# A change to a kernel

A Trainium2 kernel in raw Bass. Each change is traced through the code before it is run; then its result is given, and at the end why.

## The inputs

From the reference program:

~~~python
kernel_name = 'mk_seq_preln_d2_jaxref_r4_9aa738'
~~~

The reference program's inputs, by name, type and shape:

~~~text
L0_attn_x: float32 [4, 512, 512]
L0_attn_W_qkv: float32 [1536, 512]
L0_attn_W_o: float32 [512, 512]
L0_ffn_w1: float32 [1365, 512]
L0_ffn_w3: float32 [1365, 512]
L0_ffn_w2: float32 [512, 1365]
L1_attn_W_xproj: float32 [160, 512]
L1_attn_W_dt: float32 [512, 128]
L1_attn_b_dt: float32 [512]
L1_attn_A_log: float32 [512, 16]
L1_attn_D_param: float32 [512]
L1_ffn_ln1_w: float32 [512]
L1_ffn_ln2_w: float32 [512]
L1_ffn_kv_d_w: float32 [512, 128]
L1_ffn_q_d_w: float32 [512, 128]
L1_ffn_k_u_w: float32 [128, 256]
L1_ffn_v_u_w: float32 [128, 512]
L1_ffn_q_u_w: float32 [128, 256]
L1_ffn_rope_k_w: float32 [512, 256]
L1_ffn_rope_q_w: float32 [128, 256]
L1_ffn_o_w: float32 [512, 512]
L1_ffn_sh_gate: float32 [512, 256]
L1_ffn_sh_up: float32 [512, 256]
L1_ffn_sh_down: float32 [256, 512]
L1_ffn_r_gate: float32 [7, 512, 256]
L1_ffn_r_up: float32 [7, 512, 256]
L1_ffn_r_down: float32 [7, 256, 512]
L1_ffn_router_w: float32 [512, 7]
L1_ffn_router_b: float32 [7]
~~~

## The kernel

This version passes the check below. Parts that the changes do not touch are left out, as marked.

~~~python
from contextlib import ExitStack
import numpy as np
import concourse.bass as bass
from concourse import mybir
F32 = mybir.dt.float32
F32R = mybir.dt.float32r
BF16 = mybir.dt.bfloat16
U32 = mybir.dt.uint32
I32 = mybir.dt.int32
ALU = mybir.AluOpType
ACT = mybir.ActivationFunctionType
AX = mybir.AxisListType
P = 128
B, T, C = 4, 512, 512
# ... lines 15 to 21 left out
NM = -(-HID // P)
# ... lines 23 to 31 left out
TSIZE = 2 * NK * P + C
# ... lines 33 to 51 left out
def stack_of(h, j):
    r = NT + 2 * h + j
    return divmod(r, NT) if r < NG * NT else None
def d_transposes():
    for i in range(NT):
        yield ("stack", 1, 0, i), ("dve", "act")[i % 2]
    for u in range(NU + 2):
        h, i = divmod(u, NT)
# ... lines 60 to 82 left out
def build(nc, x_in, pack_in, packb_in, wqkv_in, tern_in, exp_in, tern_q, xg, yg, out):
    KB = 1024
# ... lines 85 to 90 left out
    def at(name, shape, dtype, reg, off=0):
        return nc.alloc_sbuf_tensor_at(name, shape, dtype, offset=offs[reg] + off)
# ... lines 93 to 95 left out
    region("tern", 3 * TSIZE * 4)
# ... lines 97 to 105 left out
    tern = at("tern", [P, 3, TSIZE], F32R, "tern")
# ... lines 107 to 110 left out
    VA = at("VA", [P, NT, NP, 3, HD], F32, "tern")
# ... lines 112 to 148 left out
    GEQ = small("GEQ", [P, NT, 8])
    SLM = small("SLM", [P, 2, NT, 8])
    SLF = small("SLF", [P, 2, NT])
    IDX = small("IDX", [P, 2, NT], U32)
    EBC = small("EBC", [P, OVER, NR])
    EBF = small("EBF", [P, OVER])
    EBI = small("EBI", [P, OVER], I32)
    ONES = at("ONES", [P, P], F32, "ones")
    XNT = at("XNT", [P, NK, T], F32, "arena", 16 * KB)
    QN = at("QN", [P, NT, 32, HD], F32, "arena")
    QKS = at("QKS", [P, 2, 2 * GH, T], F32R, "arena", 24 * KB)
    STK = at("STK", [P, 4, 2 * GH, 4, HD], F32R, "arena", 40 * KB)
    QT = at("QT", [P, NK, T], F32, "arena", 24 * KB)
    KT = at("KT", [P, NK, T], F32, "arena", 32 * KB)
    PT = at("PT", [P, 2, 2, 3 * T], F32, "arena", 40 * KB)
    RA = at("RA", [P, T], F32, "arena", 64 * KB)
    TD = at("TD", [P, T], F32, "arena", 0)
    RDEN = at("RDEN", [P, 16], F32, "arena", 2 * KB)
    AOD = at("AOD", [P, NT, C], F32, "tern")
    AOT = at("AOT", [P, NK, T], F32, "arena", 16 * KB)
    M1 = at("M1", [P, 32, HD], F32, "arena", 48 * KB)
    M2 = at("M2", [P, 32, HD], F32, "arena", 52 * KB)
    SQ = at("SQ", [P, 32, HD], F32, "arena", 56 * KB)
    KVD = at("KVD", [P, T], F32, "tern", 8 * KB)
    QD = at("QD", [P, T], F32, "tern", 10 * KB)
    PD = at("PD", [P, 3, T], F32, "arena", 48 * KB)
    PTD = at("PTD", [P, 3, T], F32, "arena", 54 * KB)
    XNH = at("XNH", [P, NK, T], F32R, "arena")
    XNL = at("XNL", [P, NK, T], F32R, "arena", 8 * KB)
    BTH = at("BTH", [P, 2, T], F32, "arena", 16 * KB)
    BG1 = at("BG1", [P, 2, T], F32, "arena", 20 * KB)
    BG = at("BG", [P, 2, T], F32, "arena", 24 * KB)
    BGH = at("BGH", [P, 2, T], F32R, "arena", 28 * KB)
    BGL = at("BGL", [P, 2, T], F32R, "arena", 32 * KB)
    DL = at("DL", [P, NK, T], F32, "arena")
    U = at("U", [P, NK, T], F32, "arena", 8 * KB)
    DA = at("DA", [P, 2, 2, T], F32, "arena", 24 * KB)
    HS = at("HS", [P, 2, 2, T], F32, "arena", 32 * KB)
    Y = at("Y", [P, NK, T], F32, "arena", 40 * KB)
    DR = at("DR", [P, T], F32, "arena", 48 * KB)
    HC = at("HC", [P, 2, 2, T], F32, "tern")
    R1 = at("R1", [96, T], F32, "tern", 8 * KB)
    BCS = at("BCS", [96, T], BF16, "tern", 10 * KB)
# ... lines 192 to 197 stand in the diff
    ETH = at("ETH", [P, 2, T], F32, "arena", 4 * KB)
    EG1 = at("EG1", [P, 2, T], F32, "arena", 36 * KB)
    ETHF = at("ETHF", [P, 2, T], F32, "arena", 50 * KB)
    EGF = at("EGF", [P, 2, T], F32, "arena", 54 * KB)
    XS = at("XS", [P, NT, C], F32, "v1")
    XB = at("XB", [P, 2, C], F32, "keep", 16 * KB)
    XBT = at("XBT", [P, 2, NK, P], F32, "keep", 20 * KB)
    HB = at("HB", [P, 2, EI], F32, "arena", 50 * KB)
    HBT = at("HBT", [P, 2, 2, P], F32, "arena", 52 * KB)
    ETB = at("ETB", [P, 2, EI], F32, "arena", 54 * KB)
    EGB = at("EGB", [P, 2, EI], F32, "arena", 56 * KB)
    YB = at("YB", [P, 2, C], F32, "arena", 60 * KB)
    GR = (at("GR0", [P, 4, C], F32, "keep", 16 * KB), at("GR1", [P, 2, C], F32, "keep", 24 * KB),
          at("GR2", [P, 2, C], F32, "arena", 60 * KB))
    WF = at("WF", [P, 4, ESIZE], F32, "arena")
    RAW = at("RAW", [P, 2, TSIZE], F32, "ring", 2 * ESIZE * 4)
    LT = at("LT", [P, 2, TSIZE], F32, "keep", 8 * KB)
    assert offs["arena"] + 66 * KB <= 229344, offs["arena"] + 66 * KB - 229344
    def cst(name):
        a, b = PACK[name]
        return pack[:, a:b]
    wo = cst("wo").rearrange("p (k n) -> p k n", k=NK)
    wo1 = cst("wo1").rearrange("p (k n) -> p k n", k=NK)
    wx = cst("wx").rearrange("p (k n) -> p k n", k=NK)
    wbc = cst("wbc").rearrange("p (k n) -> p k n", k=NK)
    wdt = cst("wdt")
    wkvd = cst("wkvd").rearrange("p (k n) -> p k n", k=NK)
    wqd = cst("wqd").rearrange("p (k n) -> p k n", k=NK)
    wq, wk, wv = cst("wq"), cst("wk"), cst("wv")
    wkr = cst("wkr").rearrange("p (k n) -> p k n", k=NK)
    wr = cst("wr").rearrange("p (k n) -> p k n", k=NK)
    ident = cst("ident")
    cos_a = cst("cos").rearrange("p (i d) -> p i d", i=NT)
    sin_a = cst("sin").rearrange("p (i d) -> p i d", i=NT)
    cos_d = cst("cosd").rearrange("p (i s d) -> p i s d", i=NT, s=2)
    sin_d = cst("sind").rearrange("p (i s d) -> p i s d", i=NT, s=2)
    sel = packb[0:96, 0:NS * P].rearrange("p (r n) -> p r n", n=P)
    identb, mask_q, lower, onesb = (packb[:, NS * P + n * P:NS * P + (n + 1) * P] for n in range(4))
    wqkv = ring[:, 0:2, :].rearrange("p s n -> p (s n)").rearrange("p (k n) -> p k n", k=NK)
    x_rows = x_in.rearrange("(b i p) c -> b p i c", b=B + 1, p=P)
    out_rows = out.rearrange("(b i p) c -> b p i c", b=B, p=P)
    A_PLACE = {0: (0, 0), 1: (1, 512), 3: (1, 896), 2: (2, 1024)}
    A_UNIT = [(0, 0, 512), (1, 512, 512), (2, 1024, 256)]
    with ExitStack() as ctx:
        ps = ctx.enter_context(nc.psum_tensor("ps", [P, 8, 512], F32))
        sems = []
        def sem(name):
            s = ctx.enter_context(nc.semaphore(name))
            sems.append(s.num)
            return s
# ... lines 248 to 296 left out
        a_exp = sem("a_exp")
        a_pv = sem("a_pv")
        a_sel = sem("a_sel")
        a_recip = sem("a_recip")
        ones_a = sem("ones_a")
        thr_sum = sem("thr_sum")
        recip_done = sem("recip_done")
        a_head = sem("a_head")
        d_scores = sem("d_scores")
        d_max = sem("d_max")
        d_exp = sem("d_exp")
        d_pv = sem("d_pv")
        d_head = sem("d_head")
        proj_done = sem("proj_done")
        b_h1 = sem("b_h1")
        b_h3 = sem("b_h3")
        b_tanh = sem("b_tanh")
        b_g1 = sem("b_g1")
        b_g = sem("b_g")
        b_hi = sem("b_hi")
        b_lo = sem("b_lo")
        b_down = sem("b_down")
        c_dr = sem("c_dr")
        c_drs = sem("c_drs")
        c_bc = sem("c_bc")
        c_split = sem("c_split")
        c_z = sem("c_z")
        c_abs = sem("c_abs")
        c_exp = sem("c_exp")
        c_ln = sem("c_ln")
        c_rb = sem("c_rb")
        c_bt = sem("c_bt")
        c_bt_out = sem("c_bt_out")
        c_delta = sem("c_delta")
        c_u = sem("c_u")
        c_ut = sem("c_ut")
        c_ut_out = sem("c_ut_out")
        c_ut_first = sem("c_ut_first")
        c_zero = sem("c_zero")
        c_ub = sem("c_ub")
        c_b = sem("c_b")
        c_rowC = sem("c_rowC")
        c_da = sem("c_da")
# ... lines 340 to 345 stand in the diff
        e_zb = sem("e_zb")
        e_sig = sem("e_sig")
        e_step = sem("e_step")
        e_gate = sem("e_gate")
        e_up = sem("e_up")
        e_tanh = sem("e_tanh")
        e_g1 = sem("e_g1")
        e_ge = sem("e_ge")
        e_down = sem("e_down")
        e_acc = sem("e_acc")
        e_comb = sem("e_comb")
        r_mask = sem("r_mask")
        r_count = sem("r_count")
        r_step = sem("r_step")
        r_idx = sem("r_idx")
        r_over = sem("r_over")
        m_x = sem("m_x")
        m_xt = sem("m_xt")
        m_g = sem("m_g")
        m_tanh = sem("m_tanh")
        m_eg = sem("m_eg")
        m_h = sem("m_h")
        m_t = sem("m_t")
        m_ht = sem("m_ht")
        m_d = sem("m_d")
        m_y = sem("m_y")
        assert max(sems) - min(sems) == len(sems) - 1
        HIGH = (slice(0, 2), slice(0, 4, 2))
        LOW = (slice(2, 4), slice(1, 4, 2))
        def stack_parts(g, i, z):
            st = STK[:, i].rearrange("p (s h) a d -> p s h a d", s=2)[:, z]
            qn = QN[:, i].rearrange("p (s h) (o d) -> p s h o d", s=2, o=1)[:, z, GH * g:GH * (g + 1)]
            return st, qn.to_broadcast([P, GH, 2, HD])
        def tile(i):
            return slice(i * P, (i + 1) * P)
        def t_bank(pe, key):
            if T_BEFORE[key]:
                t_emptied(pe, T_BEFORE[key])
            return T_BANK[key]
        def t_emptied(eng, key):
            eng.wait_ge(t_free[T_ENGINE[key]], T_COUNT[key])
        def pe_norm(pe, k, i):
            pe.wait_ge(n_xn, 4 * k + i + 1)
# ... lines 389 to 480 left out
        def heads_of(p):
            g, o = divmod(p, 2)
# ... lines 483 to 510 left out
        def pe_B(pe, experts):
# ... lines 512 to 520 left out
            def up(m):
# ... lines 522 to 527 left out
                for n in range(2):
                    if m >= 2:
                        pe.wait_ge(b_g if n else b_g1, m - 1)
                    for k in range(NK):
                        for a in range(2):
                            w = (n * NK + k) * P
                            last = pe.matmul(ps[:, h_bank(m) + n], tern[:, m % 3, w:w + P], parts[a][:, k],
                                             start=(k + a == 0), stop=(k == NK - 1 and a == 1))
                    last.then_inc(b_h3 if n else b_h1, 1)
            def down(m):
                pe.wait_ge(b_hi, m + 1)
                pe.wait_ge(b_lo, m + 1)
                for i in range(NT):
                    for a in range(2):
                        last = pe.matmul(ps[:, 4 + i], (BGH, BGL)[a][:, m % 2, tile(i)],
                                         tern[:, m % 3, 2 * NK * P:TSIZE],
# ... lines 544 to 553 left out
        def pe_C_prep(pe, experts):
            def low_rank(h):
                half = slice(2 * P * h, 2 * P * (h + 1))
                for k in range(NK):
                    last = pe.matmul(ps[:, 5, half], wx[:, k], XNT[:, k, half], start=(k == 0), stop=(k == NK - 1),
                                     skip_group_check=True)
                last.then_inc(c_dr, 1)
            def expert(n, k0, k1):
                if experts:
                    pe_E_part(pe, 1, n, k0, k1)
            pe.wait_ge(b_g, NM)
            expert(0, 0, NK)
            pe_norm(pe, 2, 0)
            expert(1, 0, 1)
            pe_norm(pe, 2, 1)
            expert(1, 1, 2)
            t_emptied(pe, ("norm", 2, 1))
            pe.wait_ge(x_added, NT + 2)
            low_rank(0)
            pe_norm(pe, 2, 2)
            pe_norm(pe, 2, 3)
            expert(1, 2, 3)
            t_emptied(pe, ("norm", 2, 3))
            pe.wait_ge(c_drs, 1)
            low_rank(1)
            expert(1, 3, NK)
            pe.wait_ge(x_added, 2 * NT)
            pe.wait_ge(c_drs, 2)
            for j in range(NK):
                pe.matmul(ps[:, z_bank(j)], wdt[:, tile(j)], DR[:], start=True, stop=True).then_inc(c_z, 1)
            for k in range(NK):
                last = pe.matmul(ps[0:96, 7], wbc[:, k], XNT[:, k], start=(k == 0), stop=(k == NK - 1))
            last.then_inc(c_bc, 1)
            for j in range(NK):
                pe.wait_ge(c_u, j + 1)
                for i in range(NT):
                    last = pe.transpose(ps[:, z_bank(j), tile(i)], U[:, j, tile(i)], ident)
                last.then_inc(c_ut, 1)
                if j == 1:
                    pe.wait_ge(c_rb, 1)
                    for i in range(NT):
                        last = pe.transpose(ps[:, 5, i * 32:(i + 1) * 32], RB[0:32, tile(i)], ident[0:32, 0:32])
                    last.then_inc(c_bt, 1)
        def pe_C_row(pe, n):
            if n == 0:
                pe.wait_ge(c_split, 6)
# ... lines 600 to 605 stand in the diff
        def pe_C_b(pe, u):
            n, q = divmod(u, 2)
            pe.wait_ge(c_ub, NT * (n + 2) if u else NT)
            if u == 0:
                pe.wait_ge(c_ut_first, 2)
            elif u > 1:
                pe.wait_ge(c_scan, u - 1)
            for jj in range(2):
                for i in range(NT):
                    last = pe.transpose(ps[:, 2 * q + jj, tile(i)], ub(n, i)[:, tile(2 * q + jj)], ident)
            last.then_inc(c_b, 1)
        def pe_C_out(pe, experts):
            pe.wait_ge(c_yt, NK)
            for i in range(NT):
                bank = t_bank(pe, ("y", i))
                for j in range(NK):
                    last = pe.transpose(ps[:, bank, tile(j)], Y[:, j, tile(i)], ident)
                last.then_inc(t_full, 1)
            if experts:
                pe.wait_ge(c_hc, 2 * NS)
                pe.wait_ge(m_y, NB)
                pe.wait_ge(m_ht, NB)
                pe_E_down(pe, 0)
            for i in range(NT):
                pe_norm(pe, 3, i)
                if experts and i != 2:
                    pe_E_down(pe, i + 1 if i < 2 else i)
        def pe_D(pe, experts):
            t_emptied(pe, ("norm", 3, NT - 1))
            for n, w in enumerate((wkvd, wqd)):
                for k in range(NK):
                    last = pe.matmul(ps[:, 2 + n], w[:, k], XNT[:, k], start=(k == 0), stop=(k == NK - 1))
                last.then_inc(lat_done, 1)
            pe.wait_ge(lat_copied, 2)
            if experts:
                pe.wait_ge(e_acc, NT)
            for i in range(NT):
                if i >= 2:
                    pe.wait_ge(rope_parts, 3 * NT + 3 * (i - 1))
                    pe.wait_ge(p_copied, i - 1)
                    pe.wait_ge(v_copied, NT + i - 1)
                b0 = 2 + 3 * (i % 2)
                pe.matmul(ps[:, b0], QD[:, tile(i)], wq, start=True, stop=True)
# ... lines 649 to 660 left out
            for u in range(NU + 4):
                if u < NU:
                    h, i = divmod(u, NT)
                    g, hh = divmod(h, GH)
# ... lines 665 to 683 left out
                if u >= 4:
                    v = u - 4
                    h, i = divmod(v, NT)
# ... lines 687 to 696 left out
        def copy_p(eng, copy, v):
# ... lines 698 to 702 left out
            copy(PTD[:, v % 3, 0:n], ps[:, T_BANK[key], 0:n]).then_inc(t_free[T_ENGINE[key]], 1)
# ... lines 704 to 792 left out
                    pe.wait_ge(e_ge, 2)
                if b >= 2:
                    pe.wait_ge(m_ht, b - 1)
            for k in range(k0, k1):
                last = pe.matmul(ps[:, g_bank(b)], XBT[:, b % 2, k], weights(b)[:, k * C:(k + 1) * C],
                                 start=(k == 0), stop=(k == NK - 1), skip_group_check=True)
            if k1 == NK:
                last.then_inc(m_g, 1)
        def pe_block_t(pe, b):
            pe.wait_ge(m_h, b + 1)
            for m in range(2):
                last = pe.transpose(ps[:, g_bank(b), tile(m)], HB[:, b % 2, tile(m)], ident)
            last.then_inc(m_t, 1)
        def pe_block_down(pe, b):
            pe.wait_ge(m_ht, b + 1)
            pe.wait_ge(dn_loaded[b % w_slots()], 16 * (b // w_slots() + 1))
            if crowded[0]:
                pe.wait_ge(m_xt, min(b + 3, NB))
                if b:
                    pe.wait_ge(m_y, b)
            elif b < 2:
                pe.wait_ge(e_acc, NT)
            else:
                pe.wait_ge(m_y, b - 1)
            for m in range(2):
                c = GU + m * C
                last = pe.matmul(ps[:, d_bank(b)], HBT[:, b % 2, m], weights(b)[:, c:c + C],
                                 start=(m == 0), stop=(m == 1))
            last.then_inc(m_d, 1)
        def pe_scan(pe, experts):
            if not experts:
                pe.wait_ge(masks_loaded, 16)
            pe_C_b(pe, 0)
            if experts:
                pe.wait_ge(e_ge, 2)
            pe_C_b(pe, 1)
            pe_C_row(pe, 0)
            for n in range(NS):
                up = experts and 0 <= n - 1 < NB
                down = experts and 0 <= n - 2 < NB
                if up:
                    pe_block_up(pe, n - 1, 0, 2)
                if experts and n < NB:
                    pe_block_x(pe, n)
                if n + 1 < NS:
                    pe_C_b(pe, 2 * n + 2)
                if n:
                    pe_C_row(pe, n)
                if up:
                    pe_block_up(pe, n - 1, 2, 3)
                if down:
                    pe_block_t(pe, n - 2)
                if up:
                    pe_block_up(pe, n - 1, 3, NK)
                if down:
                    pe_block_down(pe, n - 2)
                if n + 1 < NS:
                    pe_C_b(pe, 2 * n + 3)
        def pe_experts(pe):
            pe_logits(pe)
            pe_E_part(pe, 0, 0, 0, NK)
            pe_counts(pe)
            pe_E_part(pe, 0, 1, 0, NK)
            pe_E_part(pe, 1, 0, 0, NK)
            pe_E_part(pe, 1, 1, 0, NK)
            for i in range(NT):
                pe_E_down(pe, i)
            pe_block_x(pe, 0)
            for b in range(NB + 1):
                if b + 1 < NB:
                    pe_block_x(pe, b + 1)
                if b < NB:
                    pe_block_up(pe, b, 0, 2)
                if b:
                    pe_block_t(pe, b - 1)
                if b < NB:
                    pe_block_up(pe, b, 2, NK)
                if b:
                    pe_block_down(pe, b - 1)
        def v_stats(v, k, i, src):
            v.bn_stats(ST6[:, i], src).then_inc(n_stats, 1)
            v.wait_ge(n_stats, 4 * k + i + 1)
            v.bn_aggr(MV[:, i], ST6[:, i]).then_inc(n_aggr, 1)
        def v_normalize(v, k, i):
            v.wait_ge(n_rstd, 4 * k + i + 1)
            v.wait_ge(n_aggr, 4 * k + i + 1)
            n = T_INDEX["norm", k, i]
            if k == 4:
                v.wait_ge(d_pv, NU)
                v.scalar_tensor_tensor(XS[:, i], ACC[:, i], RS[:, i, 1:2], cst("ln2row"), ALU.mult,
                                       ALU.mult).then_inc(n_xn, 1)
                v.wait_ge(n_xn, 4 * k + i + 1)
                v.tensor_tensor(ACC[:, i], ACC[:, i], X[:, i], ALU.add).then_inc(y_base, 1)
                return
# ... lines 887 to 892 left out
        def v_evac_scaled(v, k, i, dst, w):
            v.wait_ge(t_full, T_INDEX["norm", k, i] + 1)
            v.tensor_tensor(dst[:, :, tile(i)],
                            ps[:, T_BANK["norm", k, i]].rearrange("p (j t) -> p j t", j=NK),
                            w.rearrange("p (j t) -> p j t", t=1).to_broadcast([P, NK, P]),
                            ALU.mult).then_inc(t_free["dve"], 1)
        def evac_stack(eng, copy, s, g, i):
# ... lines 900 to 903 left out
            copy(QKS[:, g % 2, :, tile(i)],
                 ps[:, T_BANK[key]].rearrange("p (j t) -> p j t", j=2 * GH)).then_inc(t_free[T_ENGINE[key]], 1)
        def t_copy(eng, copy, key, dst):
            eng.wait_ge(t_full, T_INDEX[key] + 1)
            copy(dst, ps[:, T_BANK[key]].rearrange("p (j t) -> p j t", j=NK)).then_inc(t_free[T_ENGINE[key]], 1)
# ... lines 909 to 911 left out
        def v_head(v, h):
# ... lines 913 to 916 left out
            v.tensor_tensor(AOD[:, :, h * HD:(h + 1) * HD], o[:, :, 0:HD],
                            DN[:, h % 2].rearrange("p (i d) -> p i d", d=1).to_broadcast([P, NT, HD]),
                            ALU.mult).then_inc(d_head, 1)
        def v_A_pair(v, p):
# ... lines 921 to 928 left out
            v.transpose(RA[:].rearrange("p (k r) -> p k r", r=32),
                        RDEN[:].rearrange("p (k o) -> p k o", o=1).to_broadcast([P, 16, 32])).then_inc(a_recip, 1)
# ... lines 931 to 935 left out
        def v_A(v, experts):
# ... lines 937 to 943 left out
            for i in range(NT + 1):
                if i < NT:
# ... lines 946 to 950 left out
                    v.tensor_tensor(M1[:], qk, cos_a[:, i:i + 1, :].to_broadcast([P, 32, HD]),
                                    ALU.mult).then_inc(rope_parts, 1)
                    for z in range(2):
                        v.tensor_tensor(M2[:, :, z::2], qk[:, :, 1 - z::2],
                                        sin_a[:, i:i + 1, z::2].to_broadcast([P, 32, HD // 2]),
# ... lines 956 to 959 left out
                if i:
# ... lines 961 to 965 left out
                    v.tensor_tensor(QN[:, j], QN[:, j],
                                    RN[:, j].rearrange("p (h d) -> p h d", d=1).to_broadcast([P, 32, HD]),
# ... lines 968 to 1029 left out
        def v_quantise(v, m):
# ... lines 1031 to 1035 left out
            for n, c in enumerate(cols):
                v.scalar_tensor_tensor(tern[:, m % 3, c], raw[:, c], THR[:, n:n + 1], LT[:, m % 2, c],
# ... lines 1038 to 1074 left out
                    v_stats(v, 2, i, X[:, i])
                if i:
                    v_normalize(v, 2, i - 1)
        def v_C_prep(v, experts):
            if experts:
                v_E_gate(v, 1)
                v_E_up(v, 1)
            if not experts:
                for j in range(3):
                    v.wait_ge(quant_stored[j], 16 * ((NM - 1 - j) // 3 + 1))
            def delta(j):
                v.wait_ge(c_ln, j + 1)
                v.scalar_tensor_tensor(DL[:, j], ps[:, z_bank(j)], NBD[:, j:j + 1], U[:, j], ALU.max,
                                       ALU.add).then_inc(c_delta, 1)
                v.wait_ge(c_delta, j + 1)
                v.scalar_tensor_tensor(U[:, j], DL[:, j], cst("bdt")[:, j:j + 1], XNT[:, j], ALU.add,
                                       ALU.mult).then_inc(c_u, 1)
            delta(0)
            delta(1)
            if experts:
                xs_all_sent(v)
            else:
                v.wait_ge(zeros_sent, 16 * -(-NB // NT))
            for j in range(2):
                v.wait_ge(c_ut, j + 1)
                v.tensor_copy(UT[:, :, tile(j)],
                              ps[:, z_bank(j)].rearrange("p (i d) -> p i d", i=NT)).then_inc(c_ut_first, 1)
            v.wait_ge(c_bt, 1)
            v.tensor_copy(BT[:], ps[:, 5, 0:P].rearrange("p (i n) -> p i n", i=NT)).then_inc(c_bt_out, 1)
            delta(2)
            delta(3)
        def p_split(p, experts):
            if experts:
                xs_all_sent(p)
            p.wait_ge(c_rb, 1)
            p.tensor_copy(BCS[:], RB[:]).then_inc(c_split, 1)
            p.wait_ge(c_split, 1)
            p.tensor_tensor(R1[:], RB[:], BCS[:], ALU.subtract).then_inc(c_split, 1)
            p.wait_ge(c_split, 2)
            for p0 in (32, 64):
                p.tensor_copy(BCS[p0:p0 + 32], R1[p0:p0 + 32]).then_inc(c_split, 1)
            p.wait_ge(c_split, 4)
            p.tensor_tensor(R1[64:96], R1[64:96], BCS[64:96], ALU.subtract).then_inc(c_split, 1)
# ... lines 1118 to 1128 stand in the diff
        def v_C_out(v, u):
            n, q = divmod(u, 2)
            v.wait_ge(c_rowC, n + 1)
# ... lines 1132 to 1139 stand in the diff
                v_C_out(v, u - 1)
        def v_E_gate(v, m):
            v.wait_ge(e_tanh, m + 1)
            v.scalar_tensor_tensor(eg(m), eth(m), 1.0, ps[:, e_bank(m, 0)],
                                   ALU.add, ALU.mult).then_inc(e_g1, 1)
        def v_E_up(v, m):
            v.wait_ge(e_up, m + 1)
            v.wait_ge(e_g1, m + 1)
            v.tensor_tensor(GE[m][:], eg(m), ps[:, e_bank(m, 1)], ALU.mult).then_inc(e_ge, 1)
        def v_E_acc(v, i):
            v.wait_ge(e_down, i + 1)
            v.scalar_tensor_tensor(ACC[:, i], ps[:, e_down_bank(i)], 1.0 / (2 * SCALING), ACC[:, i], ALU.mult,
                                   ALU.add).then_inc(e_acc, 1)
        def v_block(v, b):
            v.wait_ge(m_tanh, b + 1)
            if b >= 2:
                v.wait_ge(m_h, b - 1)
            v.scalar_tensor_tensor(EGB[:, b % 2], ETB[:, b % 2], 1.0, ps[:, g_bank(b), 0:EI], ALU.add,
                                   ALU.mult).then_inc(m_eg, 1)
            v.wait_ge(m_eg, b + 1)
            if b >= 2:
                v.wait_ge(m_t, b - 1)
            v.tensor_tensor(HB[:, b % 2], EGB[:, b % 2], ps[:, g_bank(b), EI:2 * EI], ALU.mult).then_inc(m_h, 1)
        def v_combine(v, n):
            i, k = divmod(n, 2)
            v.wait_ge(moved[n], 32)
            if k:
                v.wait_ge(e_comb, n)
            v.scalar_tensor_tensor(ACC[:, i], gathered(n), WK[:, i, k:k + 1], ACC[:, i], ALU.mult,
                                   ALU.add).then_inc(e_comb, 1)
        def gathered(n):
            return GR[0][:, n] if n < 4 else GR[n // 2 - 1][:, n % 2]
        def block_xt(eng, copy, b):
            eng.wait_ge(m_x, b + 1)
            if b >= 2:
                eng.wait_ge(m_g, b - 1)
            copy(XBT[:, b % 2], ps[:, x_bank(b)].rearrange("p (j t) -> p j t", j=NK)).then_inc(m_xt, 1)
        def block_ht(eng, copy, b):
            eng.wait_ge(m_t, b + 1)
            if b >= 2:
                eng.wait_ge(m_d, b - 1)
            copy(HBT[:, b % 2], ps[:, g_bank(b), 0:EI].rearrange("p (j t) -> p j t", j=2)).then_inc(m_ht, 1)
        def block_y(eng, copy, b):
# ... lines 1183 to 1185 left out
            copy(YB[:, b % 2], ps[:, d_bank(b)]).then_inc(m_y, 1)
# ... lines 1187 to 1206 left out
        def v_C_end(v, experts):
            for j in range(NK):
                v.wait_ge(c_y, 2 * NS - 3 + j // 2)
                v.scalar_tensor_tensor(Y[:, j], XNT[:, j], cst("dpar")[:, j:j + 1], Y[:, j], ALU.mult,
# ... lines 1211 to 1224 left out
        def v_D(v, experts):
            for i in range(NT):
# ... lines 1227 to 1233 left out
                for s in range(2):
                    ins = v.tensor_tensor(m1[:, s], r[:, s], cos_d[:, i, s:s + 1, :].to_broadcast([P, NH, RD]),
                                          ALU.mult)
                ins.then_inc(rope_parts, 1)
                for z in range(2):
                    a, b = z * RD // 2, (1 - z) * RD // 2
                    for s in range(2):
                        ins = v.tensor_tensor(m2[:, s, :, a:a + RD // 2], r[:, s, :, b:b + RD // 2],
                                              sin_d[:, i, s:s + 1, a:a + RD // 2].to_broadcast([P, NH, RD // 2]),
# ... lines 1243 to 1249 left out
            for u in range(NU + 4):
                h, i = divmod(u, NT)
# ... lines 1252 to 1280 left out
        def v_route(v):
# ... lines 1282 to 1288 left out
            v.tensor_tensor(RT[:], lg, cst("rb").rearrange("p (o e) -> p o e", o=1).to_broadcast([P, NT, 8]),
# ... lines 1290 to 1302 left out
            iota = cst("iota").rearrange("p (o e) -> p o e", o=1).to_broadcast([P, NT, 8])
            for k in range(2):
                ins = v.tensor_tensor(OH[:, k], iota, IF8[:, :, k:k + 1].to_broadcast([P, NT, 8]), ALU.is_equal)
            link(ins)
            v.tensor_tensor(MB[:], OH[:, 0], OH[:, 1], ALU.add).then_inc(r_mask, 1)
            link(v.tensor_tensor(WK[:], V8[:, :, 0:2], RSUM[:].rearrange("p (i o) -> p i o", o=1).to_broadcast([P, NT, 2]),
                                 ALU.mult))
        def v_slots(v):
# ... lines 1311 to 1315 left out
            def row(name, shape, axis):
                return cst(name).rearrange(f"p ({'o n' if axis == 1 else 'n o'}) -> p {'o n' if axis == 1 else 'n o'}",
                                           o=1).to_broadcast(shape)
            v.wait_ge(r_count, 1)
            cum = ps[:, r_bank(), 32:64].rearrange("p (i e) -> p i e", e=8)
            tot = ps[:, r_bank(), 64:72].rearrange("p (e o) -> p e o", o=1).to_broadcast([P, 8, OVER])
# ... lines 1322 to 1328 left out
            link(v.tensor_tensor(GEQ[:], GEQ[:], OVS[:].rearrange("p (o e) -> p o e", o=1).to_broadcast([P, NT, 8]),
                                 ALU.mult))
            link(v.tensor_tensor(CU[:], CU[:], GEQ[:], ALU.add))
            link(v.tensor_tensor(SLM[:], OH[:], CU[:].rearrange("p (o i) e -> p o i e", o=1).to_broadcast([P, 2, NT, 8]),
# ... lines 1333 to 1335 left out
            link(v.tensor_tensor(EBC[:], row("over", [P, OVER, NR], 2),
                                 OVE[:, 0:NR].rearrange("p (o e) -> p o e", o=1).to_broadcast([P, OVER, NR]),
# ... lines 1338 to 1340 left out
        def s_copy_bank(s, key, dst):
            t_copy(s, s.copy, key, dst)
# ... lines 1343 to 1384 left out
        def s_v(s, k, i):
            s.wait_ge(v_done, NT * k + i + 1)
            v = ps[:, 4 + 3 * (i % 2)]
            if k:
                ins = s.copy(V1[:, i, :, 0:HD], v.rearrange("p (h d) -> p h d", d=HD))
            else:
                ins = s.copy(VA[:, i, :, 0::2], v.rearrange("p (h o d) -> p h o d", o=2, d=HD))
            ins.then_inc(v_copied, 1)
        def s_B(s, experts):
            for i in range(NT):
                key = ("norm", 1, i)
                s.wait_ge(t_full, T_INDEX[key] + 1)
                s.copy(XNH[:, :, tile(i)], ps[:, T_BANK[key]].rearrange("p (j t) -> p j t", j=NK)).then_inc(n_hi, 1)
            if not experts:
                s.wait_ge(thr_ready, 5)
            for m in range(NM):
# ... lines 1401 to 1407 left out
                s.copy(BGH[:, m % 2], BG[:, m % 2]).then_inc(b_hi, 1)
        def s_C_prep(s, experts):
            if experts:
                s_tanh(s, 1)
            s.preload_act_table_set("natural_log_exp_and_others")
            for h in range(2):
                for i in (2 * h, 2 * h + 1):
                    s_copy_bank(s, ("norm", 2, i), XNT[:, :, tile(i)])
                half = slice(2 * P * h, 2 * P * (h + 1))
                s.wait_ge(c_dr, h + 1)
                s.copy(DR[:, half], ps[:, 5, half]).then_inc(c_drs, 1)
            for j in range(NK):
                s.wait_ge(c_z, j + 1)
                s.activation(U[:, j], ps[:, z_bank(j)], ACT.Abs, bias=cst("bdt")[:, j:j + 1]).then_inc(c_abs, 1)
                s.wait_ge(c_abs, j + 1)
                s.activation(U[:, j], U[:, j], ACT.Exp, scale=-1.0).then_inc(c_exp, 1)
                s.wait_ge(c_exp, j + 1)
                s.activation(U[:, j], U[:, j], ACT.Ln, bias=1.0).then_inc(c_ln, 1)
                if j == 2:
                    if not experts:
                        for m in range(3):
                            s.wait_ge(quant_stored[m], 16 * ((NM - 1 - m) // 3 + 1))
                    s.wait_ge(c_bc, 1)
                    s.copy(RB[:], ps[0:96, 7]).then_inc(c_rb, 1)
        def s_C_decay(s, u):
            n, q = divmod(u, 2)
            if n == 0:
                s.wait_ge(c_delta, 2 * q + 2)
                s.wait_ge(c_zero, 1)
            if u >= 2:
                s.wait_ge(c_scan, u - 1)
            for jj in range(2):
                j = 2 * q + jj
                s.activation(DA[:, u % 2, jj, 1:T], DL[:, j, 1:T], ACT.Exp,
                             scale=AN[:, j * NS + n:j * NS + n + 1],
                             bias=AB[:, j * NS + n:j * NS + n + 1]).then_inc(c_da, 1)
        def s_C_ub(s, n, i):
            if n >= 2 and i == 0:
                s.wait_ge(c_b, 2 * (n - 1))
            s.activation(ub(n, i), UT[:, i], ACT.Copy, scale=BT[:, i, n:n + 1]).then_inc(c_ub, 1)
        def s_C_ub_half(s, q):
            half = slice(2 * P * q, 2 * P * (q + 1))
            if q == 0:
                s.wait_ge(c_ut_first, 2)
                s.wait_ge(c_bt_out, 1)
            else:
# ... lines 1454 to 1459 stand in the diff
            s_C_decay(s, 1)
            for j in range(2, NK):
                s.wait_ge(c_ut, j + 1)
                s.copy(UT[:, :, tile(j)], ps[:, z_bank(j)].rearrange("p (i d) -> p i d", i=NT)).then_inc(c_ut_out, 1)
# ... lines 1464 to 1469 stand in the diff
                def ub_part(i):
                    if m + 1 < NS:
                        s_C_ub(s, m + 1, i)
                ub_part(0)
                ub_part(1)
                if experts and 0 <= n < NB:
                    block_xt(s, s.copy, n)
                s_C_decay(s, 2 * m)
                if done:
                    block_ht(s, s.copy, n - 2)
                ub_part(2)
# ... lines 1481 to 1486 stand in the diff
            if experts:
                block_ht(s, s.copy, NB - 1)
                block_y(s, s.copy, NB - 1)
        def s_experts(s):
            s_route(s)
            for m in range(2):
                s_tanh(s, m)
            xs_all_sent(s)
            s.wait_ge(e_up, 2)
            for b in range(2):
                load_rows(s, b)
            block_xt(s, s.copy, 0)
            load_rows(s, 2)
            for b in range(NB + 1):
                if b + 1 < NB:
                    block_xt(s, s.copy, b + 1)
                if b + 3 < NB:
                    load_rows(s, b + 3)
                if b:
                    block_ht(s, s.copy, b - 1)
                if b < NB:
                    s_block_tanh(s, b)
                if b:
                    block_y(s, s.copy, b - 1)
                    store_rows(s, b - 1)
        def s_D(s, experts):
            s.wait_ge(lat_done, 1)
            s.copy(KVD[:], ps[:, 2]).then_inc(lat_copied, 1)
            s.wait_ge(lat_done, 2)
            s.copy(QD[:], ps[:, 3]).then_inc(lat_copied, 1)
            for i in range(NT):
                b0 = 2 + 3 * (i % 2)
                s.wait_ge(qk_done, NT + i + 1)
                qn = QN[:, i].rearrange("p (s h) d -> p s h d", s=2)
                for z, scale in enumerate((SCALE, 1.0)):
                    ins = s.activation(qn[:, z, :, 0:RD],
                                       ps[:, b0 + z, 0:C // 2].rearrange("p (h d) -> p h d", d=RD),
                                       ACT.Copy, scale=scale)
                ins.then_inc(p_copied, 1)
                s_v(s, 1, i)
            for i in range(NT):
                if T_ENGINE["stack", 1, 0, i] == "act":
                    evac_stack(s, s.copy, 1, 0, i)
            for u in range(NU + 2):
                h, i = divmod(u, NT)
                if u < NU:
# ... lines 1533 to 1537 left out
                    if i % 2 == 0 and stack_of(h, i // 2) and T_ENGINE[("stack", 1, *stack_of(h, i // 2))] == "act":
                        evac_stack(s, s.copy, 1, *stack_of(h, i // 2))
                if u >= 2 and T_ENGINE["p", u - 2] == "act":
                    copy_p(s, s.copy, u - 2)
# ... lines 1542 to 1591 left out
                p.tensor_tensor(st[:, :, LOW[z]], qn, st[:, :, HIGH[z]].bitcast(F32),
                                ALU.subtract).then_inc(stack_ready, 1)
        def p_A_select(p, n):
            p.wait_ge(a_exp, 3 * (n + 1))
            square = PT[:, n % 2].rearrange("p x (k q) -> p (x k) q", q=P)
            for blocks in (square[:, 7::12], square[:, 0:21:4]):
                ins = p.affine_select(blocks, blocks, [[0, blocks.shape[1]], [1, P]], ALU.is_ge, 0.0, base=0, channel_multiplier=-1)
            ins.then_inc(a_sel, 1)
        def p_scatter(p):
            p.wait_ge(r_idx, 1)
            for i in range(NT):
                for k in range(2):
                    p.indirect_dma_start(xg, bass.IndirectOffsetOnAxis(ap=IDX[:, k, i:i + 1], axis=0), XS[:, i],
                                         None).then_inc(moved[2 * i + k], 16)
        def p_gather(p, n):
            i, k = divmod(n, 2)
            if n == 0:
                for j in range(2):
                    p.wait_ge(y_stored[j], 16 * (NB // 2))
            p.indirect_dma_start(gathered(n), None, yg,
                                 bass.IndirectOffsetOnAxis(ap=IDX[:, k, i:i + 1], axis=0)).then_inc(moved[n], 16)
        def xs_all_sent(eng):
            for n in range(2 * NT):
                eng.wait_ge(moved[n], 16)
        def p_settle(p):
            for n in range(2 * NT):
                p.wait_ge(moved[n], 32)
            p.dma_reset(range(moved[0].num, moved[-1].num + 1))
        def p_A(p, link, experts):
            p.memset(VA[:, :, :, 1], 1.0).then_inc(ones_a, 1)
            for i in range(NT):
                p_rstd(p, link, 0, i)
            if experts:
                p_scatter(p)
            for n in range(NP):
                p_A_select(p, n)
            if not experts:
                for m in range(2):
                    p_below(p, m)
            for i in range(NT):
                p_rstd(p, link, 1, i)
            if not experts:
                for m in range(2, NM):
# ... lines 1635 to 1643 stand in the diff
                p.tensor_tensor(y, y, HC[:, q], ALU.add).then_inc(c_y, 1)
            p.wait_ge(c_ub, NT * (NS + 1))
            p.memset(V1[:, :, :, HD:HD + 1], 1.0).then_inc(ones_set, 1)
        def p_D(p, link, experts):
            for i in range(NT):
                p_rstd(p, link, 3, i)
            for g in range(NG):
                for i in range(NT):
                    p_stack(p, g, i)
                    if experts and 1 <= g <= NT and i % 2:
                        p_gather(p, 2 * (g - 1) + i // 2)
            for i in range(NT):
                p_rstd(p, link, 4, i)
        def clear():
            nc.all_engine_barrier(sems_to_clear=range(min(sems), max(sems) + 1))
        def prologue():
            with nc.Block() as block:
                @block.sync
                def _(sp):
                    sp.dma_start(pack[:, NLATE:], pack_in[:, NLATE:]).then_inc(const_loaded, 16)
                    sp.dma_start(X[:], x_rows[0]).then_inc(x_loaded, 16)
                    sp.dma_start(wqkv[:], wqkv_in.rearrange("p (k n) -> p k n", k=NK)).then_inc(wqkv_loaded, 16)
                    sp.wait_ge(x_loaded, 16)
                    sp.wait_ge(wqkv_loaded, 16)
                @block.gpsimd
                def _(p):
                    p.memset(HALF[:], -0.5)
                    p.memset(EPS[:], HEAD_EPS)
                    p.memset(PR[:, :, NR:8], -1.0)
                    p.memset(XS[:], 0.0)
                @block.scalar
                def _(s):
                    s.wait_ge(const_loaded, 16)
                    s.activation(AN[:], cst("alog"), ACT.Exp).then_inc(an_exp, 1)
                @block.vector
                def _(v):
                    v.memset(ONES[:], 1.0)
                    v.wait_ge(an_exp, 1)
                    v.tensor_scalar(AN[:], AN[:], -1.0, None, ALU.mult).then_inc(an_neg, 1)
                    v.tensor_scalar(NBD[:], cst("bdt"), -1.0, None, ALU.mult)
                    v.wait_ge(an_neg, 1)
                    v.tensor_tensor(AB[:].rearrange("p (j n) -> p j n", j=NK), AN[:].rearrange("p (j n) -> p j n", j=NK),
                                    cst("bdt").rearrange("p (j n) -> p j n", n=1).to_broadcast([P, NK, NS]), ALU.mult)
            clear()
        def load_tern(sp, m):
            if m >= 3:
                sp.wait_ge(b_down, m - 2)
            sp.dma_start(tern[:, m % 3].bitcast(F32), tern_q[m]).then_inc(tern_loaded[m % 3], 16)
# ... lines 1692 to 1707 left out
        def store_chunk(sp, m):
            sp.dma_start(tern_q[m], tern[:, m % 3].bitcast(F32)).then_inc(quant_stored[m % 3], 16)
# ... lines 1710 to 1859 left out
def kernel(**inputs):
# ... lines 1861 to 1912 left out
    tern = np.zeros((NM, P, TSIZE), np.float32)
    for n, name in enumerate(("L0_ffn_w1", "L0_ffn_w3")):
        w = np.zeros((NM * P, C), np.float32)
        w[:HID] = a[name]
        tern[:, :, n * NK * P:(n + 1) * NK * P] = w.reshape(NM, P, NK, P).transpose(0, 3, 2, 1).reshape(NM, P, -1)
    w = np.zeros((NM * P, C), np.float32)
    w[:HID] = a["L0_ffn_w2"].T
    tern[:, :, 2 * NK * P:] = w.reshape(NM, P, C)
# ... lines 1921 to 1926 left out
    arrays = {
        "x": np.concatenate([a["L0_attn_x"].reshape(B * T, C), np.zeros((T, C), np.float32)]), "pack": pack, "packb": packb,
        "wqkv": np.ascontiguousarray(channel_blocks(a["L0_attn_W_qkv"].T)), "tern": tern, "experts": experts,
# ... lines 1930 to 1940 left out
~~~

## The check

Each version is built for the chip and then run in the instruction-level simulator with its race detector on. The run must end, and the outputs must be finite and agree with the reference within bounds. A version can fail by a data race, a semaphore race, a deadlock, NaN or inf, wrong values, a read of memory that it has not written, or a refusal by the build. The simulator fills memory that was never written with NaN and refuses most reads of bytes that still belong to an earlier tile.

## Change 1, to the kernel above

~~~diff
--- before.py
+++ after.py
@@ -192,6 +192,7 @@
     BT = at("BT", [P, NT, 32], F32, "tern", 11 * KB)
     RB = at("RB", [96, T], F32, "tern", 16 * KB)
     UT = at("UT", [P, NT, C], F32, "v1")
+    CR = (at("CR0", [P, T], F32, "tern", 16 * KB), at("CR1", [P, T], F32, "arena", 48 * KB))
     UBO = at("UBO", [P, NT, C], F32, "arena", 8 * KB)
     UBE = (at("UBE0", [P, 2, C], F32, "keep", 24 * KB), at("UBE1", [P, 2, C], F32, "tern", 12 * KB))
     GE = (at("GE0", [P, T], F32, "arena", 58 * KB), at("GE1", [P, T], F32, "arena", 64 * KB))
@@ -340,6 +341,8 @@
         ones_set = sem("ones_set")
         c_scan = sem("c_scan")
         c_hc = sem("c_hc")
+        c_crow = sem("c_crow")
+        c_hp = sem("c_hp")
         c_y = sem("c_y")
         c_yt = sem("c_yt")
         e_logit = sem("e_logit")
@@ -600,6 +603,7 @@
                 pe.wait_ge(c_ut_out, 1)
             else:
                 pe.wait_ge(c_hc, 2 * n)
+                pe.wait_ge(c_crow, n)
             pe.matmul(ps[:, 4], sel[:, n], BCS[:], start=True, stop=True).then_inc(c_rowC, 1)
         def ub(n, i):
             return UBO[:, i] if n % 2 else UBE[i // 2][:, i % 2]
@@ -1118,11 +1122,13 @@
             p.wait_ge(c_split, 5)
             p.tensor_copy(BCS[64:96], R1[64:96]).then_inc(c_split, 1)
         def v_C_scan(v, u):
-            q = u % 2
+            n, q = divmod(u, 2)
             v.wait_ge(c_b, u + 1)
             v.wait_ge(c_da, 2 * (u + 1))
             if u >= 2:
                 v.wait_ge(c_hc, u - 1)
+                if q:
+                    v.wait_ge(c_hp, n)
             v.tensor_tensor_scan(HS[:, q].rearrange("p j t -> p (j t)"), DA[:, q].rearrange("p j t -> p (j t)"),
                                  ps[:, 2 * q:2 * q + 2].rearrange("p j t -> p (j t)"), 0.0, ALU.mult,
                                  ALU.add).then_inc(c_scan, 1)
@@ -1132,8 +1138,12 @@
             v.wait_ge(c_scan, u + 1)
             if u >= 4:
                 v.wait_ge(c_y, u - 3)
-            dst = Y[:, 2 * q:2 * q + 2] if n == 0 else HC[:, q]
-            v.tensor_tensor(dst, HS[:, q], ps[:, 4:5, :].to_broadcast([P, 2, T]), ALU.mult).then_inc(c_hc, 1)
+            if q:
+                dst = Y[:, 2] if n == 0 else HC[:, 1, 0]
+                v.tensor_tensor(dst, HS[:, 1, 0], ps[:, 4], ALU.mult).then_inc(c_hc, 1)
+            else:
+                dst = Y[:, 0:2] if n == 0 else HC[:, 0]
+                v.tensor_tensor(dst, HS[:, 0], ps[:, 4:5, :].to_broadcast([P, 2, T]), ALU.mult).then_inc(c_hc, 1)
         def v_C_step(v, u):
             v_C_scan(v, u)
             if u:
@@ -1454,6 +1464,13 @@
                 s.wait_ge(c_ut_out, 2)
             for i in range(NT):
                 s.activation(ub(0, i)[:, half], UT[:, i, half], ACT.Copy, scale=BT[:, i, 0:1]).then_inc(c_ub, 1)
+        def s_C_crow(s, n):
+            s.wait_ge(c_rowC, n + 1)
+            if n == 0:
+                s.wait_ge(c_bt, 1)
+            if n >= 2:
+                s.wait_ge(c_hp, n - 1)
+            s.copy(CR[n % 2][:], ps[:, 4]).then_inc(c_crow, 1)
         def s_scan(s, experts):
             s_C_decay(s, 0)
             s_C_ub_half(s, 0)
@@ -1464,6 +1481,7 @@
             s_C_ub_half(s, 1)
             for i in range(NT):
                 s_C_ub(s, 1, i)
+            s_C_crow(s, 0)
             for m in range(1, NS):
                 n = m - 1
                 done = experts and 0 <= n - 2 < NB
@@ -1481,6 +1499,7 @@
                 if experts and 0 <= n - 1 < NB:
                     s_block_tanh(s, n - 1)
                 ub_part(3)
+                s_C_crow(s, m)
                 s_C_decay(s, 2 * m + 1)
                 if done:
                     block_y(s, s.copy, n - 2)
@@ -1635,9 +1654,21 @@
                     p_below(p, m)
         def p_C(p, experts):
             p_split(p, experts)
+            def product(n):
+                p.wait_ge(c_scan, 2 * n + 2)
+                p.wait_ge(c_crow, n + 1)
+                if n >= 2:
+                    p.wait_ge(c_y, 2 * n - 2)
+                dst = Y[:, 3] if n == 0 else HC[:, 1, 1]
+                p.tensor_tensor(dst, HS[:, 1, 1], CR[n % 2][:], ALU.mult).then_inc(c_hp, 1)
+            product(0)
             for u in range(2, 2 * NS):
-                q = u % 2
+                n, q = divmod(u, 2)
+                if q:
+                    product(n)
                 p.wait_ge(c_hc, u + 1)
+                if q:
+                    p.wait_ge(c_hp, n + 1)
                 if u >= 4:
                     p.wait_ge(c_y, u - 3)
                 y = Y[:, 2 * q:2 * q + 2]
~~~

### Trace

**Step 1. The diff, hunk by hunk.**
- Hunk 1 adds CR0 (tern, 16–18 KB) and CR1 (arena, 48–50 KB), each [P, T] fp32.
- Hunk 2 adds semaphores `c_crow` and `c_hp`.
- Hunk 3: `pe_C_row` also waits `c_crow >= n` before rewriting PSUM bank 4.
- Hunk 4: odd `v_C_scan` also waits `c_hp >= n` for u >= 2.
- Hunk 5: for odd u, `v_C_out` multiplies only HS[:, 1, 0], into Y[:, 2] or HC[:, 1, 0].
- Hunk 6 adds `s_C_crow`, a ScalarE copy of bank 4 into CR.
- Hunks 7 and 8 call it after `s_C_ub(s, 1, i)`, and in each trip m between `ub_part(3)` and `s_C_decay(s, 2 * m + 1)`.
- Hunk 9: GpSimd computes HS[:, 1, 1] * CR into Y[:, 3] or HC[:, 1, 1], and the odd accumulation waits on `c_hp`.

**Step 2. Space and old owners of CR.** TSIZE = 2*4*128 + 512 = 1536, so the tern region is 3*1536*4 = 18432 bytes and CR0 ends exactly there. CR0 covers RB. RB is read by the split and by PE transposes. `s_C_crow(0)` waits `c_rowC >= 1`, whose matmul waited `c_split >= 6`, and `c_bt >= 1`, so both readers have finished. UBE1 ends at 16 KB. CR1 covers DR, whose last reader is the fourth z matmul, and ScalarE has waited `c_z >= 4` earlier. Y ends at 48 KB and HB starts at 50 KB. Both placements close on these waits.

**Step 3. Operands.** The GpSimd product reads HS and CR in SBUF and writes SBUF; no PSUM operand reaches GpSimd, which the Trainium skill (PSUM page) says it cannot access. The ScalarE copy from PSUM to SBUF is legal. All shapes are [P, 512].

**Step 4. Reuse of HS, HC and CR.** Does scan u = 3 overwrite HS[:, 1, 1] early? It waits `c_hp >= 1`, which is product(0). For u = 5 it waits 2, product(1). HC[:, 1, 1] is written by product(2) after `c_y >= 2`, the accumulation of u = 3. The value counts: u = 2 gives 1, u = 3 gives 2. CR0 is rewritten at n = 2 after `c_hp >= 1`. The accumulation of u = 3 waits `c_hc >= 4` and `c_hp >= 2`. Y[:, 3] comes from product(0) on GpSimd and is complete by that `c_hp` wait. These buffers are ordered.

**Step 5. Bank 4.** Row n waits `c_hc >= 2n` and `c_crow >= n`, so both readers of row n-1 are finished. VectorE and ScalarE may read bank 4 together after `c_rowC`; nothing orders the two reads. The Trainium skill (PSUM page) counts read against read as a collision on silicon. Whether the checker flags read pairs is not shown. In `pe_D` the separate waits on `rope_parts` and `p_copied` hint that two engines already read one bank, but the VectorE waits are omitted. This stays a possible fault.

**Step 6. ScalarE's new wait, first trips.** `s_C_crow(0)` needs row 0. PE issues it after `C_b(1)`, which needs `c_ub >= 8`; both halves of ub(0) give 8 before it. Trip m = 1: `C_b(4)` precedes row 1 and needs `c_ub >= 16`, given by 8 + ub(1) + ub(2), all issued before `s_C_crow(1)`. Its `c_scan >= 3` needs `c_da >= 6`, from decays 0, 1, 2, also earlier. The scan chain itself does not cycle.

**Step 7. Expert work interleaved with it.** In trip m (n = m-1) ScalarE now does: `block_xt(m-1)`, decay 2m, `block_ht(m-3)`, `s_C_crow(m)`, decay 2m+1, then `block_y(m-3)`. PE in iteration m does: up(m-1) part, `pe_block_x(pe, m)`, `C_b(2m+2)`, `pe_C_row(pe, m)`. Can `pe_block_x(m)` depend on `block_y(m-3)`?

The body of `pe_block_x` is left out, so the bank use must come from printed lines. Banks 0–3 hold `C_b` output and bank 4 the row. `block_ht` reads `g_bank(b)`, and PE interleaves up(b) with transposes of b-1, with reuse gated by `m_ht >= b - 1`: two g banks. One bank of eight remains for x and d. `pe_block_down` agrees: when crowded it waits `m_xt >= min(b + 3, NB)`, meaning x(b+2), the newest x issued, has been copied out, and `m_y >= b`, meaning the previous d has been copied out. Those waits fit one bank shared by x and d.

**Step 8. Consequence at m = 3.** PE iteration 2 ends with `pe_block_down(pe, 0)` into the shared bank. Iteration 3 then issues `pe_block_x(pe, 3)` into that bank, so d(0) must first be evacuated. Only `block_y(s, s.copy, 0)` does that, raising `m_y` to 1. No earlier signal can prove it: every ScalarE signal that could follow the copy comes after it in the queue. The passing version therefore must hold PE at x(3) until `m_y >= 1`.

Before the change, ScalarE reached `block_y(0)` in trip 3 after decay 7. That decay needs `c_scan >= 6`, from scan 5, whose inputs are C_b(5) and decay 5, all before PE's x(3). It was free to proceed.

After the change, trip 3 has `s.wait_ge(c_rowC, 4)` before `block_y(0)`. `c_rowC` 4 comes from `pe_C_row(pe, 3)`, which stands behind `pe_block_x(pe, 3)` in PE's queue. PE waits for `m_y`, ScalarE waits for `c_rowC`: a cycle.

**Step 9. Is there another way out?** VectorE and GpSimd cannot break it: `c_rowC` has only the row matmul as source, and all printed `block_y` calls are on `s`. ScalarE is in order, so `block_y(0)` cannot overtake the blocked copy. Down(0) itself is not the obstacle: its `m_ht >= 1` and `m_xt >= 3` come from trip 3 before the new wait. NB over 3 is needed; `p_gather` uses NB // 2 and 1024 routed rows of 128 alone make 8 blocks.

**Step 10. Weighing.** The cycle arises on every schedule once an expert pass overlaps the scan. It rests on the bank sharing inferred from `pe_block_down`, since `pe_block_x` is unprinted. The bank-4 read pair is only a possible finding. The forecast is that the run stops at trip 3 with PE and ScalarE waiting on each other.

Verdict before the run: it deadlocks (chance of passing: 17 in 100).

### Result

The version failed with a data race.

~~~text
PsumBankConflict: PSUM bank conflict (core 0): DVE READ(ps) and the earlier Activation READ(ps) both use PSUM bank 4, partitions 0-31, and nothing orders them: the earlier instruction is Activation instruction #109 and engine DVE is only synchronized with Activation instructions through #104.
Prior Instruction I-4060 : ACT TensorCopy wait:S[c_bt]>=1 out=[dt.float32@CR0_135_set:[[512, 128], [1, 512]]] in=[dt.float32@ps_set+2048:[[4096, 128], [1, 512]]]  update:S[c_crow]++1
Current Instruction I-3012 : DVE TensorTensor wait:S[c_scan]>=1 out=[dt.float32@Y_127_set:[[2048, 128], [1, 1024]]] in=[dt.float32@HS_126_set:[[2048, 128], [1, 1024]], dt.float32@ps_set+2048:[[4096, 128], [0, 2], [1, 512]]] op=AluOpType.mult  update:S[c_hc]++1
~~~

## Trying a fix

Step 5 names this pair: I-4060 is `s_C_crow(0)`; I-3012 is `v_C_out(0)`, whose `c_scan` wait is 1. DVE has seen Activation through #104, not #109. `v_C_out` needs `c_crow >= n + 1`. Step 8's likely hidden cycle needs `block_y` before the row copy.

~~~diff
--- before.py
+++ after.py
@@ -1136,4 +1136,5 @@
             n, q = divmod(u, 2)
             v.wait_ge(c_rowC, n + 1)
+            v.wait_ge(c_crow, n + 1)
             v.wait_ge(c_scan, u + 1)
             if u >= 4:
@@ -1500,8 +1501,8 @@
                     s_block_tanh(s, n - 1)
                 ub_part(3)
-                s_C_crow(s, m)
                 s_C_decay(s, 2 * m + 1)
                 if done:
                     block_y(s, s.copy, n - 2)
+                s_C_crow(s, m)
             if experts:
                 block_ht(s, s.copy, NB - 1)
~~~

Each ScalarE read of bank 4 now precedes both VectorE reads, and row n+1 waits for those. At trip 3 `block_y(0)` precedes the wait for row 3, so `m_y` can release the likely shared bank. Row m needs scans through 2m and `c_hc >= 2 * m`, which need copies through m-1. Left-out VectorE interleaving is the main remaining risk; no space is added. Chance of passing: 86 in 100.

The patched version passed the check.

The run confirms that the two edits together pass; it was not a run on a chip, and neither edit was tested alone. The `c_crow` wait cures the read pair, giving up only the two engines' freedom to read the row in either order. The copy's move rests on a guess at the left-out body of `pe_block_x`, so the cycle stays unproven. With the copy behind decay 2m+1, the new wait is what orders the pair in later rows too.

## Why change 1 failed

The deciding rule is in the Trainium skill's PSUM page: two engines may not use one bank and quadrant together, reads included. The page measured ScalarE-read against VectorE-read raising `PSUM_COLLISION`, mostly with wrong data, so an overlap would be expected to fail on a chip too; no chip run is shown here. In the original kernel VectorE was the only reader of the row in that bank.

The trace in hindsight. Step 5 found the exact pair, said "nothing orders the two reads" and cited the right page, then let it go: "Whether the checker flags read pairs is not shown." The page includes reads against reads, and the result reports the pair as a data race. The step's sentence holds for row 0. For n >= 1 the changed kernel already ordered the pair: `v_C_out(2n)` follows scan 2n+1, whose `c_da >= 4n + 4` needs decay 2n+1, issued after the copy. The hint drawn from `pe_D` proved nothing, because two wait names there do not show unordered reads.

Step 10 then misranked. The pair can be read from printed lines and arises at n = 0, while the claimed cycle arises at trip 3, so the race comes first even if the cycle is real. "Only a possible finding" was wrong.

Steps 7 to 9 inferred a wait that `pe_block_x` must hold from the waits of `pe_block_down`, and step 10 said that the cycle arises "on every schedule", though it admitted the inference. Step 8 also misplaced the end of iteration 2: `pe_C_b(pe, 7)` follows `pe_block_down(pe, 0)` there, which does not touch the claimed cycle. Whether it would have hung is not run. The patched version does not have that cycle: ScalarE issues `block_y` for block 0 ahead of the copy of row 3.

To carry over. When a change gives a PSUM bank a second reading engine in the same 32-partition quadrant, look for what orders the two readers, a direct wait or a chain through other waits; one shared producer semaphore does not order them, and read against read is a conflict.
